# A change to a kernel

A Trainium2 kernel in raw Bass. Each change is traced through the code before it is run; then its result is given, and at the end why.

## The inputs

From the reference program:

~~~python
kernel_name = 'mk_macaron_d1_jaxref_r8_1b28fb'
~~~

The reference program's inputs, by name, type and shape:

~~~text
L0_attn_x: float32 [4, 512, 128]
L0_attn_in_proj_w: float32 [772, 128]
L0_attn_conv_w: float32 [512, 4]
L0_attn_conv_b: float32 [512]
L0_attn_dt_bias: float32 [4]
L0_attn_A_log: float32 [4]
L0_attn_D: float32 [4]
L0_attn_norm_w: float32 [256]
L0_attn_out_proj_w: float32 [128, 256]
L0_attn_ln_w: float32 [128]
L0_attn_ln_b: float32 [128]
L0_ffn_Wr: float32 [128, 8]
L0_ffn_br: float32 [8]
L0_ffn_W1: float32 [8, 128, 512]
L0_ffn_b1: float32 [8, 512]
L0_ffn_W2: float32 [8, 512, 128]
L0_ffn_b2: float32 [8, 128]
~~~

## The kernel

This version passes the check below. Parts that the changes do not touch are left out, as marked.

~~~python
import concourse.bass as bass
from concourse import mybir
from contextlib import ExitStack
F32 = mybir.dt.float32
F16 = mybir.dt.float16
BF16 = mybir.dt.bfloat16
I32 = mybir.dt.int32
U32 = mybir.dt.uint32
ALU = mybir.AluOpType
ACT = mybir.ActivationFunctionType
AX = mybir.AxisListType
ds = bass.ds
P = 128
BATCH, SEQ, D = 4, 512, 128
TOK = BATCH * SEQ
NT = TOK // P
NC = SEQ // P
NE, HID, KTOP = 8, 512, 2
HC = HID // P
NG = KTOP * NT
SLOT_TILES = NG + NE - 1
TRIO = 3
SLOTS = KTOP * TOK
DENSE = SLOTS // P
XG_RING, YS_RING = 8, 12
W1W = HID + HC
W2W = HC * D + 1
INNER, STATE, HEADS, HD, TAPS = 256, 128, 4, 64, 4
CONV = INNER + 2 * STATE
IC = INNER // P
VECS = NE * HC + CONV // P + IC + NE
EPS = 1e-5
LEAST_DECAY = -100.0
RSQRT_SEED = float(0x5F3759DF)
ROUND_TO_P = 1.5 * 2.0 ** 30
MID_PAIR = SLOTS // 2
ROOT_INNER = 16.0
assert ROOT_INNER ** 2 == INNER
Z0, DT0, X0 = 0, INNER, INNER + HEADS
WCOLS = 2 * INNER + 2 * STATE + HEADS
class Steps:
    def __init__(self, engine, sem):
        self.engine, self.sem, self.n = engine, sem, 0
    def done(self, instruction):
        instruction.then_inc(self.sem, 1)
        self.n += 1
    def settle(self):
        self.engine.wait_ge(self.sem, self.n)
    def link(self, instruction):
        self.done(instruction)
        self.settle()
BLOCKS = (2, 3, 0, 1, 4, 5)
def beyond(i, n):
    return not (isinstance(i, int) and i < n)
ARRIVALS = [(t,) for t in range(6)] + [(t, t + 1) for t in range(6, DENSE, 2)]
ARRIVAL_STEP = [t - 2 for t in range(6)] + [4, 5] + [(4 * p + 1) // 3 for p in range(5, DENSE // 2)]
GROUP_OF = [g for g, tiles in enumerate(ARRIVALS) for _ in tiles]
LEAVES = [(t, t + 1) for t in range(0, DENSE - 4, 2)] + [(t,) for t in range(DENSE - 4, DENSE)]
FINAL = ((0, 4), (4, 8), (8, 12), (12, 14), (14, 16))
FIRST_ROW = 5
TURN_AT = (1, 2, 5, 3, 4)
LEAVE_STEP = [tiles[-1] + NE for tiles in LEAVES]
def arrivals_at(step):
    return [g for g, at in enumerate(ARRIVAL_STEP) if at == step]
def leaves_at(step):
    return [m for m, at in enumerate(LEAVE_STEP) if at == step]
def ring_uses(u, ring):
    return len(range(u, DENSE, ring))
def row(tensor, t):
    return tensor[:, ds(t, 1), :].rearrange("p a c -> p (a c)")
def macaron_block(nc, x, in_proj_w, conv_w, conv_b, dt_bias, A_log, D_skip, norm_w, out_proj_w,
                  ln_w, ln_b, Wr, br, W1, b1, W2, b2, out):
    ctx = ExitStack()
    with ctx:
        def sb(name, shape, dt=F32):
            return ctx.enter_context(nc.sbuf_tensor(name, shape, dt))
        def sem(name):
            return ctx.enter_context(nc.semaphore(name))
        X = sb("X", [P, NT, D])
        XN = sb("XN", [P, NT, D])
        XNT = sb("XNT", [P, TOK])
# ... lines 82 to 89 left out
        WT = sb("WT", [P, WCOLS])
# ... lines 91 to 106 left out
        after = sb("after", [P, P])
# ... lines 108 to 159 left out
        XG = sb("XG", [P, XG_RING, D])
# ... lines 161 to 163 left out
        H = [sb(f"H{u}", [P, HC, P]) for u in range(TRIO)]
        YT_all = sb("YT_all", [P, SLOTS + P])
        YS = sb("YS", [P, YS_RING, D])
        Y = YT_all[:, 0:SLOTS].rearrange("p (t k d) -> p t k d", k=KTOP, t=NT)
        Y1, Y2 = Y[:, :, 0, :], Y[:, :, 1, :]
        halves = YT_all[:, 0:SLOTS].rearrange("p (k t d) -> p k t d", k=KTOP, t=NT)
        dtr = sb("dtr", [P, NT, HEADS])
# ... lines 171 to 186 left out
        S = sb("S", [P, INNER])
# ... lines 188 to 192 left out
        O = sb("O", [P, NT, D + 1])
        res, fin = halves[:, 0, :, :], halves[:, 1, :, :]
        PS = [ctx.enter_context(nc.psum_tensor(f"PS{i}", [P, 512], F32)) for i in range(8)]
        xn_dram = nc.dram_tensor("xn_rows", [TOK, D], F32, kind="Internal").ap()
        y_dram = nc.dram_tensor("y_rows", [SLOTS, D], F32, kind="Internal").ap()
# ... lines 198 to 210 left out
        s_wrm = sem("s_wrm")
        s_wrc = sem("s_wrc")
        s_var0 = sem("s_var0")
        s_root0 = sem("s_root0")
        s_root1 = sem("s_root1")
        s_root2 = sem("s_root2")
        s_root3 = sem("s_root3")
        s_var2 = sem("s_var2")
        s_var3 = sem("s_var3")
        s_nmu = sem("s_nmu")
        s_scaled = sem("s_scaled")
        s_added = sem("s_added")
        s_rs = sem("s_rs")
        s_xn = [sem("s_xn_dve"), sem("s_xn_act")]
        s_xnd = sem("s_xnd")
        s_lnT = sem("s_lnT")
        s_xnt = sem("s_xnt")
        s_small = sem("s_small")
        s_gd = sem("s_gd")
        s_ge = sem("s_ge")
        s_picks = sem("s_picks")
        s_cnt = sem("s_cnt")
        s_ob = sem("s_ob")
        s_bf = sem("s_bf")
        s_wide = sem("s_wide")
        s_oa = sem("s_oa")
        s_idp = sem("s_idp")
        s_te = sem("s_te")
        s_rows = sem("s_rows")
        s_start = sem("s_start")
        s_gath = [sem(f"s_gath{u}") for u in range(XG_RING)]
        s_sc = [sem(f"s_sc{u}") for u in range(YS_RING)]
        s_xt = sem("s_xt")
        s_xtc = sem("s_xtc")
        s_w1 = sem("s_w1")
        s_w2 = sem("s_w2")
        s_issued = sem("s_issued")
        s_upa = sem("s_upa")
        s_upb = sem("s_upb")
        s_ra = sem("s_ra")
        s_rb = sem("s_rb")
        s_y = sem("s_y")
        s_ytw = sem("s_ytw")
        s_yo = sem("s_yo")
        s_ysc = sem("s_ysc")
        s_yl = [sem(f"s_yl{g}") for g in range(BATCH)]
        s_gated = sem("s_gated")
        s_comb = sem("s_comb")
        s_comb_pool = sem("s_comb_pool")
        s_out = sem("s_out")
        s_sp = sem("s_sp")
        s_spe = sem("s_spe")
        s_la = sem("s_la")
        s_dec = sem("s_dec")
        s_dece = sem("s_dece")
        s_proj = sem("s_proj")
        s_tap = sem("s_tap")
        s_cv = sem("s_cv")
        s_silu = sem("s_silu")
        s_table = sem("s_table")
        s_segr = sem("s_segr")
        s_tr = sem("s_tr")
        s_trb = sem("s_trb")
        s_seg = sem("s_seg")
        s_bt = sem("s_bt")
        s_es = sem("s_es")
        s_xd = sem("s_xd")
        s_xe = sem("s_xe")
        s_gmm = sem("s_gmm")
        s_mix = sem("s_mix")
        s_yp = sem("s_yp")
        s_u = sem("s_u")
        s_S = sem("s_S")
        s_kept = sem("s_kept")
        s_yt = sem("s_yt")
        s_yT = sem("s_yT")
        s_y2 = sem("s_y2")
        s_sq = sem("s_sq")
        s_sqs = sem("s_sqs")
        s_o = sem("s_o")
        s_oc = sem("s_oc")
        s_lnb = sem("s_lnb")
        block = ctx.enter_context(nc.Block())
        xf = x.rearrange("b s d -> (b s) d").rearrange("(t p) d -> p t d", p=P)
        of = out.rearrange("b s d -> (b s) d").rearrange("(t p) d -> p t d", p=P)
        N_CONST = 10
        QUARTER = NG // 4
        PARTS = (1, 2, 0, 3)
        LOGIT_BANK = (2, 2, 1, 0)
        NORM_BANK = ((3, 4, 5, 6), (3, 4, 5, 3))
        TURN_BANK = (0, 5, 6, 7, 3)
        LAST_BANK = (1, 2, 4, 0, 0)
        EARLIER = NT - NC
        N_PARAMS = 13 + 2 * IC
        WR, PARAMS, WEIGHTS = 16 * 2, 16 * N_PARAMS, 16 * (1 + NE)
        def wait_xn(engine, g):
            if g in (1, 2):
                engine.wait_ge(s_xn[1], NT + g * NC)
            else:
                engine.wait_ge(s_xn[0], NC * (1 if g == 0 else 2))
        def load_outputs(engine, layer, groups):
            for u in range(YS_RING):
                engine.wait_ge(s_sc[u], 16 * ring_uses(u, YS_RING) * (layer + 1))
            rows = y_dram.rearrange("(p t k) d -> p t k d", t=NT, k=KTOP)
            for g in groups:
                tiles = slice(g * NC, (g + 1) * NC)
                engine.dma_start(Y[:, tiles, :, :].rearrange("p t k d -> p (t k d)"),
                                 rows[:, tiles, :, :].rearrange("p t k d -> p (t k d)")).then_inc(s_yl[g], 16)
        @block.sync
        def _(sp_):
            for g in range(BATCH):
                sp_.dma_start(X[:, g * NC:(g + 1) * NC, :], xf[:, g * NC:(g + 1) * NC, :]).then_inc(s_x[g], 16)
            params = [
                (vec_rows[0:NE * HC, :], b1.rearrange("e (c p) -> (e c) p", p=P)),
                (in_rows[:, 0:2, :], in_proj_w[0:INNER, :].rearrange("(c p) d -> p c d", p=P)),
                (in_rows[:, 2:6, :], in_proj_w[INNER:INNER + CONV, :].rearrange("(c p) d -> p c d", p=P)),
                (in_rows_dt[:], in_proj_w[INNER + CONV:INNER + CONV + HEADS, :]),
                (out_rows[:], out_proj_w),
                (cw[:], conv_w.rearrange("(c p) k -> p c k", p=P)),
                (vec_rows[NE * HC:NE * HC + TAPS, :], conv_b.rearrange("(c p) -> c p", p=P)),
                (vec_rows[NE * HC + TAPS:NE * HC + TAPS + IC, :], norm_w.rearrange("(c p) -> c p", p=P)),
                (vec_rows[NE * HC + TAPS + IC:VECS, :], b2),
                (dtb[:], dt_bias.partition_broadcast(P)), (alog[:], A_log.partition_broadcast(P)),
                (lnw[:], ln_w.partition_broadcast(P)), (lnb[:], ln_b.partition_broadcast(P)),
            ]
            params += [(Dch[k * HD:(k + 1) * HD, c:c + 1], D_skip[2 * c + k:2 * c + k + 1].partition_broadcast(HD))
                       for c in range(IC) for k in range(2)]
            assert len(params) == N_PARAMS
            for dst, src in params:
                sp_.dma_start(dst, src).then_inc(s_par, 16)
            for dst, src in (
                (W1S[:, :, 0:HID], W1.rearrange("e d h -> d e h")),
                *((W2S[:, e, 0:HC * D].rearrange("p (c d) -> p c d", c=HC), W2[e].rearrange("(c p) d -> p c d", p=P))
                  for e in range(NE)),
            ):
                sp_.dma_start(dst, src).then_inc(s_w, 16)
            for layer in range(2):
                load_outputs(sp_, layer, range(BATCH))
            for g in range(BATCH):
                if g < BATCH - 1:
                    sp_.wait_ge(s_comb, 2 + g + 1)
                else:
                    sp_.wait_ge(s_comb_pool, 4)
                sp_.dma_start(of[:, g * NC:(g + 1) * NC, :], X[:, g * NC:(g + 1) * NC, :]).then_inc(s_out, 16)
            sp_.wait_ge(s_out, 16 * BATCH)
        def project_bank(n, m):
            return PS[2 + m] if n == 0 and m >= TAPS else PS[m % 2]
        def projected(n, m):
            return (1, 2, 5, 6, 3, 4)[m] if n == 0 else n * 6 + m + 1
        def heads(ap):
            return ap.rearrange("p (h d) -> p h d", h=HEADS)
        def by_chunk(k, q):
            return (decay[:, k, ds(q, 1), :].rearrange("p a h -> p (a h)").unsqueeze(2)
                    .broadcast_to([P, HEADS, HD]))
        @block.gpsimd
        def _(pool):
# ... lines 367 to 370 left out
            st.done(g.memset(centre[:], -1.0 / D))
            st.settle()
            g.affine_select(out=ident[:], in_=ident[:], compare_op=ALU.not_equal, fill=1.0, base=0,
                            pattern=[[-1, P]], channel_multiplier=1).then_inc(s_const, 1)
# ... lines 375 to 381 left out
            st.done(g.memset(ones_bf[:], 1.0))
            st.settle()
            g.affine_select(out=upto[:], in_=upto[:], compare_op=ALU.is_ge, fill=0.0, base=0,
                            pattern=[[1, P]], channel_multiplier=-1).then_inc(s_const, 1)
# ... lines 386 to 398 left out
            def transfer_written(waited=True):
                nonlocal written
                if written and waited:
                    pool.wait_ge(s_issued, written)
                written += 1
            def experts(layer):
                pool.wait_ge(s_xnd, 16 * BATCH * (layer + 1))
                for i in range(DENSE):
# ... lines 407 to 412 left out
                    g.indirect_dma_start(out=XG[:, u, :], out_offset=None, in_=xn_dram,
                                         in_offset=bass.IndirectOffsetOnAxis(ap=rows_in[:, i:i + 1], axis=0),
                                         engine_sem=s_issued
                                         ).then_inc(s_gath[u], 16)
                for m, tiles in enumerate(LEAVES):
                    for i in tiles:
                        u = i % YS_RING
                        if i == tiles[0] or (m % 2 and i < DENSE // 2):
                            pool.wait_ge(s_ysc, layer * len(LEAVES) + m + 1)
                        transfer_written(len(tiles) > 1)
                        g.indirect_dma_start(out=y_dram, in_=YS[:, u, :], in_offset=None,
                                             out_offset=bass.IndirectOffsetOnAxis(ap=rows_out[:, i:i + 1], axis=0),
                                             engine_sem=s_issued
                                             ).then_inc(s_sc[u], 16)
            def add_output(k, g_, gated):
                xb = X[:, g_ * NC:(g_ + 1) * NC, :]
                pool.wait_ge(s_gated, gated)
                return g.tensor_tensor(xb, xb, (Y1, Y2)[k][:, g_ * NC:(g_ + 1) * NC, :], ALU.add)
            def root(out, square, least, lo, hi):
                st.link(g.tensor_scalar(rv[:, lo:hi], square, least, None, ALU.add))
                return g.tensor_tensor(out[:, lo:hi], rv[:, lo:hi], minus_half[:, lo:hi], ALU.pow)
            def root0(k):
                lo, hi = k * NC, (k + 1) * NC
                pool.wait_ge(s_var0, hi)
                root(rs, mv[:, lo:hi, 1], EPS, lo, hi).then_inc(s_root0, 1)
            def join_first():
                st.link(add_output(0, 1, 1))
                add_output(1, 1, 2).then_inc(s_comb_pool, 1)
                root0(0)
                wait_xn(pool, 0)
                st.link(add_output(0, 2, 3))
                add_output(1, 2, 4).then_inc(s_comb_pool, 1)
                root0(1)
                pool.wait_ge(s_comb, 2)
                add_output(1, 3, 5).then_inc(s_comb_pool, 1)
                root0(2)
                root0(3)
            def join_last():
                st.link(add_output(0, 3, 6))
                add_output(1, 3, 7).then_inc(s_comb_pool, 1)
            def mixer():
                def segments(q, u):
                    if beyond(q, 2):
                        pool.wait_ge(s_seg, q - 1)
                    g.tensor_tensor(seg_rhs[u][:], upto[:].unsqueeze(1).broadcast_to([P, HEADS, P]),
                                    row(la, q).unsqueeze(2).broadcast_to([P, HEADS, P]), ALU.mult).then_inc(s_segr, 1)
                def mixing(q, u):
                    pool.wait_ge(s_gmm, q + 1)
                    pool.wait_ge(s_es, q + 1)
                    if beyond(q, 2):
                        pool.wait_ge(s_yp, q - 1)
                    g.tensor_tensor(mix[u][:], eseg[u][:], gm[u][:].unsqueeze(1).broadcast_to([P, HEADS, P]),
                                    ALU.mult).then_inc(s_mix, 1)
                def squares(q, u):
                    pool.wait_ge(s_sq, q + 1)
                    g.tensor_tensor(sq[u][:, 0, :], sq[u][:, 0, :], sq[u][:, 1, :], ALU.add).then_inc(s_sqs, 1)
                pool.wait_ge(s_par, PARAMS)
                def add_bias_ahead(k):
                    for n in (2, 3):
                        wait_xn(pool, n)
                    xb = X[:, k * NC:(k + 1) * NC, :]
                    g.tensor_tensor(xb, xb, lnb[:].unsqueeze(1).broadcast_to([P, NC, D]), ALU.add).then_inc(s_lnb, 1)
                def root1(k):
                    lo, hi = FINAL[k]
                    pool.wait_ge(s_oc, hi)
                    root(rs1, O[:, lo:hi, D], INNER * EPS, lo, hi).then_inc(s_root1, 1)
                def root2(k):
                    lo, hi = FINAL[k]
                    pool.wait_ge(s_root1, k + 1)
                    pool.wait_ge(s_var2, hi)
                    root(rs2, mv2[:, lo:hi, 1], EPS, lo, hi).then_inc(s_root2, 1)
                def root3(k, ready):
                    lo, hi = FINAL[k]
                    pool.wait_ge(s_root2, k + 1)
                    pool.wait_ge(s_var3, ready)
                    root(rs, mv[:, lo:hi, 1], EPS, lo, hi).then_inc(s_root3, 1)
                def weigh(k):
                    fb = fin[:, k * NC:(k + 1) * NC, :]
                    pool.wait_ge(s_scaled, k + 1)
                    st.done(g.tensor_tensor(fb, fb, lnw[:].unsqueeze(1).broadcast_to([P, NC, D]), ALU.mult))
                def add_normed(k):
                    xb = X[:, k * NC:(k + 1) * NC, :]
                    pool.wait_ge(s_lnb, BATCH)
                    st.settle()
                    g.tensor_tensor(xb, xb, fin[:, k * NC:(k + 1) * NC, :], ALU.add).then_inc(s_added, 1)
                for k in range(BATCH):
# ... lines 499 to 552 left out
        def _(pe):
            mm = nc.tensor.matmul
            def keep_busy(n, bank=0):
                for _ in range(n):
                    mm(PS[bank][:, 0:P], ones[:], ones[:], start=True, stop=True)
            def turn(n, g, source):
                for c in range(NC):
                    last = nc.tensor.transpose(PS[NORM_BANK[n][g]][:, c * P:(c + 1) * P], source[:, g * NC + c, :], ident[:])
                last.then_inc(s_lnT, 1)
            def small(n, g, bank, rhs, width):
                pe.wait_ge(s_xnt, BATCH * n + g + 1)
                for t in range(g * NC, (g + 1) * NC):
                    last = mm(bank[:, t * width:(t + 1) * width], XNT[:, t * P:(t + 1) * P], rhs, start=True, stop=True)
                return last
            def logits(n, g):
                last = small(n, g, PS[LOGIT_BANK[g]], WrC[:], NE)
                if g:
                    last.then_inc(s_small, 1)
            def turn_last(k):
                lo, hi = FINAL[k]
                if k < BATCH - 1:
                    pe.wait_ge(s_added, k + 1)
                else:
                    pe.wait_ge(s_xf, hi - EARLIER)
                if k == 0:
                    pe.wait_ge(s_silu, BATCH * 6 - 1)
                for t in range(lo, hi):
                    last = nc.tensor.transpose(PS[TURN_BANK[k]][:, (t - lo) * P:(t - lo + 1) * P], X[:, t, :], ident[:])
                last.then_inc(s_lnT, 1)
            def logits_last(k):
                lo, hi = FINAL[k]
                pe.wait_ge(s_xnt, 2 * BATCH + TURN_AT[k])
                if k == 0:
                    pe.wait_ge(s_silu, BATCH * 6)
                elif k == 2:
                    pe.wait_ge(s_oc, NT)
                for t in range(lo, hi):
                    last = mm(PS[LAST_BANK[k]][:, t * NE:(t + 1) * NE], XNT[:, t * P:(t + 1) * P], WrC[:],
                              start=True, stop=True)
                if k != 3:
                    last.then_inc(s_small, 1)
# ... lines 594 to 607 left out
            def last_logits():
                logits_last(1)
                keep_busy(14)
                turn_last(3)
                turn_last(4)
                logits_last(3)
                logits_last(4)
                turn_last(2)
                logits_last(2)
            def time_project(besides):
                pe.wait_ge(s_yl[0], 16)
                keep_busy(26)
                for k in range(BATCH):
# ... lines 621 to 636 left out
            def weights():
                pe.wait_ge(s_par, PARAMS)
                for c in range(4):
                    nc.tensor.transpose(PS[6][:, c * P:(c + 1) * P], in_rows[:, c, :], ident[:])
                for c in range(2):
                    nc.tensor.transpose(PS[7][:, c * P:(c + 1) * P], in_rows[:, 4 + c, :], ident[:])
                nc.tensor.transpose(PS[7][:, 256:256 + HEADS], in_rows_dt[:], ident[0:HEADS, 0:HEADS])
                nc.tensor.transpose(PS[7][:, 260:260 + VECS], vec_rows[:], ident[0:VECS, 0:VECS])
                for c in range(IC):
                    last = nc.tensor.transpose(PS[5][:, c * P:(c + 1) * P], out_rows[:, c * P:(c + 1) * P], ident[:])
                last.then_inc(s_prep, 1)
# ... lines 648 to 664 left out
                def arrive(g):
                    if G0 + g:
                        pe.wait_ge(s_xtc, G0 + g)
                    for k, i in enumerate(ARRIVALS[g]):
                        u = i % XG_RING
                        pe.wait_ge(s_gath[u], 16 * (layer * ring_uses(u, XG_RING) + i // XG_RING + 1))
                        last = nc.tensor.transpose(PS[0][:, k * P:(k + 1) * P],
                                                   XG[:, u, :], ident[:])
                    last.then_inc(s_xt, 1)
# ... lines 674 to 687 left out
                def down(j):
                    w = j % TRIO
                    pe.wait_ge(s_w2, B0 + j + 1)
                    pe.wait_ge(s_ra, B0 + j + 1)
                    pe.wait_ge(s_rb, B0 + j + 1)
                    if B0 + j >= 2:
                        pe.wait_ge(s_ytw, B0 + j - 1)
                    for c in range(HC):
                        last = mm(PS[1 + 6 * (j % 2)][:, 0:P], W2B[w][:, c * D:(c + 1) * D], H[w][:, c, :],
                                  start=(c == 0), stop=(c == HC - 1))
                    last.then_inc(s_y, 1)
                def leave(m):
                    pe.wait_ge(s_ytw, B0 + min(LEAVES[m][-1] + NE, SLOT_TILES))
                    if L0 + m:
                        pe.wait_ge(s_ysc, L0 + m)
                    for k, i in enumerate(LEAVES[m]):
                        last = nc.tensor.transpose(PS[6][:, k * P:(k + 1) * P],
                                                   YT_all[:, i * P:(i + 1) * P], ident[:])
                    last.then_inc(s_yo, 1)
# ... lines 707 to 718 left out
            def mixer():
                def project(n, m):
                    k = BLOCKS[m]
                    if m == 0 and not beyond(n, 1):
                        pe.wait_ge(s_xnt, BATCH + 1)
                    if 2 <= m and (n or m < TAPS):
                        pe.wait_ge(s_cv, n * TAPS + (m - 1))
                    elif beyond(n, 1):
                        pe.wait_ge(s_silu, n * 6 - 1 + m)
                    w0 = X0 + k * P if k < TAPS else Z0 + (k - TAPS) * P
                    mm(project_bank(n, m)[:], WT[:, w0:w0 + P], XNT[:, ds(n * SEQ, SEQ)], start=True,
                       stop=True).then_inc(s_proj, 1)
                def segments(q, u):
                    pe.wait_ge(s_segr, q + 1)
                    if beyond(q, 1):
                        pe.wait_ge(s_es, q)
                    mm(PS[5][:], after[:], seg_rhs[u][:].rearrange("p h t -> p (h t)"), start=True,
                       stop=True).then_inc(s_seg, 1)
                def batch(b, last_batch=False):
                    first = isinstance(b, int) and b == 0
                    def s1(c):
                        q = b * NC + c
                        tile = slice(c * P, (c + 1) * P)
                        if c == 0:
                            pe.wait_ge(s_silu, 6 if first else b * 6 + TAPS)
                        if c >= 2:
                            pe.wait_ge(s_xe, b * (NC - 1) + (c - 1))
# ... lines 746 to 792 left out
                    def s3(c):
                        q = b * NC + c
                        pe.wait_ge(s_yt, q + 1)
                        if not (first and c == 0):
                            pe.wait_ge(s_y2, q)
                        if c + 1 < NC - 1:
                            pe.wait_ge(s_S, b * (NC - 1) + (c + 2))
                        for i in range(IC):
                            last = nc.tensor.transpose(PS[7][:, i * P:(i + 1) * P], yt[c % 2][:, i * P:(i + 1) * P], ident[:])
                        last.then_inc(s_yT, 1)
# ... lines 803 to 837 left out
                def project_out(q, c):
                    pe.wait_ge(s_y2, q + 1)
                    if beyond(q, 1):
                        pe.wait_ge(s_oc, q)
                    for i in range(IC):
                        mm(PS[4][:, 0:D], y2T[:, c, i, :], WoT[:, i, :], start=(i == 0), stop=(i == IC - 1))
                    pe.wait_ge(s_sqs, q + 1)
                    mm(PS[4][:, D:D + 1], sq[c % 2][:, 0, :], ones[:, 0:1], start=True, stop=True).then_inc(s_o, 1)
# ... lines 846 to 862 left out
        def _(act):
            A = nc.scalar.activation
            st = Steps(act, s_act)
            def apply(n, tiles):
                for t in tiles:
                    A(XN[:, t, :], X[:, t, :], ACT.Identity, bias=shift[:, t:t + 1],
                      scale=rs[:, t:t + 1]).then_inc(s_xn[1], 1)
            def store(n, g):
                act.wait_ge(s_xn[1], (n // 2) * (NT + 2 * NC) + (g + 1) * NC)
                act.dma_start(xn_dram.rearrange("(p t) d -> p t d", p=P)[:, g * NC:(g + 1) * NC, :],
                              XN[:, g * NC:(g + 1) * NC, :]).then_inc(s_xnd, 16)
            def turned(n, g):
                act.wait_ge(s_lnT, BATCH * n + g + 1)
                A(XNT[:, g * SEQ:(g + 1) * SEQ], PS[NORM_BANK[n][g]][:], ACT.Copy).then_inc(s_xnt, 1)
            def first_logits():
                for g in range(BATCH):
                    turned(0, g)
                    if g == 1:
                        act.wait_ge(s_wrm, 1)
                        A(WrC[:], PS[1][:, 0:NE], ACT.Copy).then_inc(s_wrc, 1)
                act.wait_ge(s_rs, 1)
                for g in range(BATCH):
                    apply(0, range(g * NC, (g + 1) * NC))
                    if g:
                        store(0, g - 1)
                store(0, BATCH - 1)
# ... lines 889 to 901 left out
            def turned_last(k):
                lo, hi = FINAL[k]
                act.wait_ge(s_lnT, 2 * BATCH + TURN_AT[k])
                A(XNT[:, lo * P:hi * P], PS[TURN_BANK[k]][:, 0:(hi - lo) * P], ACT.Copy).then_inc(s_xnt, 1)
            def normed(k):
                act.wait_ge(s_nmu, k + 1)
                for t in range(*FINAL[k]):
                    last = A(fin[:, t, :], res[:, t, :], ACT.Identity, bias=nmu[:, t:t + 1], scale=rs2[:, t:t + 1])
                    if t < FINAL[k][1] - 1:
                        st.done(last)
                last.then_inc(s_scaled, 1)
            def last_rows(k):
                act.wait_ge(s_rs, 3 + TURN_AT[k])
                apply(2, range(*FINAL[k]))
# ... lines 916 to 945 left out
            def experts(layer):
# ... lines 947 to 957 left out
                def weights_of(j):
                    w = j % TRIO
                    e = act.value_load(te_i[0:1, j:j + 1], min_val=0, max_val=NE - 1)
                    if B0 + j >= TRIO:
                        act.wait_ge(s_upb, B0 + j - TRIO + 1)
                        act.wait_ge(s_ra, B0 + j - TRIO + 1)
                        act.wait_ge(s_rb, B0 + j - TRIO + 1)
                    A(W1B[w][:], W1S[:, ds(e, 1), :].rearrange("p a h -> p (a h)"), ACT.Copy).then_inc(s_w1, 1)
                def relu(j):
                    w = j % TRIO
                    act.wait_ge(s_upb, B0 + j + 1)
                    act.wait_ge(s_w1, B0 + j + 1)
                    if B0 + j >= TRIO:
                        act.wait_ge(s_y, B0 + j - TRIO + 1)
                    for c in range(2):
                        last = A(H[w][:, 2 + c, :], PS[4 + j % 2][:, c * P:(c + 1) * P], ACT.Relu,
                                 bias=W1B[w][:, HID + 2 + c:HID + 3 + c])
                    last.then_inc(s_rb, 1)
                def copy_out(m):
                    act.wait_ge(s_yo, L0 + m + 1)
                    tiles = LEAVES[m]
                    for i in tiles:
                        u = i % YS_RING
                        if layer * DENSE + i >= YS_RING:
                            act.wait_ge(s_sc[u], 16 * (layer * ring_uses(u, YS_RING) + i // YS_RING))
                    u, n = tiles[0] % YS_RING, len(tiles)
                    A(YS[:, u:u + n, :].rearrange("p t d -> p (t d)"), PS[6][:, 0:n * P],
                      ACT.Copy).then_inc(s_ysc, 1)
# ... lines 986 to 997 left out
            def gated(layer, g, k):
                act.wait_ge(s_yl[g], 16 * (layer + 1))
                Yk = (Y1, Y2)[k]
                for t in range(g * NC, (g + 1) * NC):
                    last = A(Yk[:, t, :], Yk[:, t, :], ACT.Copy, scale=gate[:, k, t:t + 1])
                    if t < (g + 1) * NC - 1:
                        st.done(last)
                last.then_inc(s_gated, 1)
            def mixer():
                def tap(n, m):
                    k = BLOCKS[m]
                    act.wait_ge(s_proj, projected(n, m))
                    if beyond(n, 1):
                        act.wait_ge(s_silu, n * 6 - 6 + (m + 1))
                    A(acc[m][:], PS[m % 2][:], ACT.Identity, bias=cb[:, k:k + 1],
                      scale=cw[:, k, TAPS - 1:TAPS]).then_inc(s_tap, 1)
                def silu(n, m):
                    if m < TAPS:
                        act.wait_ge(s_cv, n * TAPS + (m + 1))
                        if beyond(n, 1):
                            act.wait_ge(s_yp, n * NC)
                        A(conv[BLOCKS[m]][:], acc[m][:], ACT.Silu).then_inc(s_silu, 1)
                    else:
                        act.wait_ge(s_proj, projected(n, m))
                        A(gz[:, m - TAPS, ds(n * NC, NC), :].rearrange("p c t -> p (c t)"), project_bank(n, m)[:],
                          ACT.Silu).then_inc(s_silu, 1)
                def decays(q, u):
                    act.wait_ge(s_seg, q + 1)
                    if beyond(q, 2):
                        act.wait_ge(s_mix, q - 1)
                    A(eseg[u][:].rearrange("p h t -> p (h t)"), PS[5][:], ACT.Exp).then_inc(s_es, 1)
                def copy_out(q):
                    act.wait_ge(s_o, q + 1)
                    A(row(O, q), PS[4][:, 0:D + 1], ACT.Copy).then_inc(s_oc, 1)
                def load_table(function):
                    A(spare[:], ones[:, 0:1], function).then_inc(s_table, 1)
                def batch(b, last_batch=False):
                    first = isinstance(b, int) and b == 0
                    def copy_b(c):
                        act.wait_ge(s_trb, b * (NC - 1) + (c + 1))
                        if c >= 2:
                            act.wait_ge(s_u, b * (NC - 1) + (c - 1))
                        elif not first:
                            act.wait_ge(s_u, b * (NC - 1))
                        A(btok[c % 2][:], PS[4][:, 2 * P:3 * P], ACT.Copy).then_inc(s_bt, 1)
                    def squares(c):
                        q = b * NC + c
                        act.wait_ge(s_y2, q + 1)
                        if not (first and c < 2):
                            act.wait_ge(s_o, q - 1)
                        A(sq[c % 2][:], y2T[:, c, :, :], ACT.Square).then_inc(s_sq, 1)
# ... lines 1049 to 1114 left out
        def _(dve):
            v = nc.vector
            st = Steps(dve, s_dve)
            side = Steps(dve, s_side)
            def rsqrt(r, val, tmp, besides=None):
                k = 0
                def link(instruction):
                    nonlocal k
                    st.done(instruction)
                    if besides:
                        besides(k)
                        k += 1
                    st.settle()
                link(v.tensor_scalar(r.bitcast(I32), val.bitcast(I32), -0.5, RSQRT_SEED, ALU.mult, ALU.add))
                for _ in range(3):
                    link(v.tensor_tensor(tmp, r, r, ALU.mult))
                    link(v.scalar_tensor_tensor(out=tmp, in0=tmp, scalar=-0.5, in1=val, op0=ALU.mult, op1=ALU.mult))
                    link(v.scalar_tensor_tensor(out=r, in0=tmp, scalar=1.5, in1=r, op0=ALU.add, op1=ALU.mult))
            def in_turn(action, tiles):
                return lambda k: action(tiles[k]) if k < len(tiles) else None
            def statistics(src, t):
                side.done(v.bn_stats(stats[:, t, :], src[:, t, :]))
            def scales(lo, hi, besides=None):
                side.settle()
                for t in range(lo, hi):
                    st.done(v.bn_aggr(mv[:, t, :], stats[:, t, :]))
                st.settle()
                st.link(v.tensor_scalar(rv[:, lo:hi], mv[:, lo:hi, 1], EPS, None, ALU.add))
                rsqrt(rs[:, lo:hi], rv[:, lo:hi], rt[:, lo:hi], besides)
            def input_statistics(k):
                if k:
                    dve.wait_ge(s_comb_pool, k)
                else:
                    dve.wait_ge(s_comb, 1)
                for t in range(k * NC, (k + 1) * NC):
                    statistics(X, t)
                side.settle()
                for t in range(k * NC, (k + 1) * NC):
                    v.bn_aggr(mv[:, t, :], stats[:, t, :]).then_inc(s_var0, 1)
            def norm(k):
                dve.wait_ge(s_root0, k + 1)
                dve.wait_ge(s_xnd, 16 * BATCH)
                for t in range(k * NC, (k + 1) * NC):
                    v.tensor_scalar(XN[:, t, :], X[:, t, :], mv[:, t, 0:1], rs[:, t:t + 1],
                                    ALU.subtract, ALU.mult).then_inc(s_xn[0], 1)
            def input_shift(k):
                dve.wait_ge(s_root0, k + 1)
                minus_mean(k * NC, (k + 1) * NC)
            def parameters():
                dve.wait_ge(s_par, PARAMS)
                dve.wait_ge(s_w1s, 1)
                for c in range(IC):
                    st.done(v.tensor_scalar(diagD[:, c, :], ident[:], Dch[:, c:c + 1], None, ALU.mult))
                st.settle()
            def logits(ready, bank, lo, hi):
                dve.wait_ge(s_small, ready)
                st.link(v.tensor_tensor(lg[:, lo:hi, :],
                                        PS[bank][:, lo * NE:hi * NE].rearrange("p (t e) -> p t e", e=NE),
                                        rs[:, lo:hi].unsqueeze(2).broadcast_to([P, hi - lo, NE]), ALU.mult))
                st.link(v.tensor_tensor(lg[:, lo:hi, :], lg[:, lo:hi, :],
                                        BrS[:].unsqueeze(1).broadcast_to([P, hi - lo, NE]), ALU.add))
            def best(t):
                side.done(v.max(top[:, t, :], lg[:, t, :]))
            def which(lo, hi):
                side.settle()
                for t in range(lo, hi):
                    st.done(v.max_index(topi[:, t, :], top[:, t, :], lg[:, t, :]))
            def minus_mean(lo, hi):
                v.scalar_tensor_tensor(out=shift[:, lo:hi], in0=mv[:, lo:hi, 0], scalar=-1.0, in1=rs[:, lo:hi],
                                       op0=ALU.mult, op1=ALU.mult).then_inc(s_rs, 1)
            def route(layer):
                v.tensor_tensor(gd[:], top[:, :, 1], top[:, :, 0], ALU.subtract).then_inc(s_gd, 1)
                st.settle()
                st.link(v.tensor_copy(topf[:], topi[:, :, 0:KTOP]))
                for k in range(KTOP):
                    st.done(v.tensor_tensor(pick[:, k, :, :], iota_e[:].unsqueeze(2).broadcast_to([P, NE, NT]),
                                            topf[:, :, k].unsqueeze(1).broadcast_to([P, NE, NT]), ALU.is_equal))
                st.settle()
                v.tensor_tensor(picks_bf[:].rearrange("p (e t) -> p e t", e=NE), pick[:, 0, :, :], pick[:, 1, :, :],
                                ALU.add).then_inc(s_picks, 1)
# ... lines 1195 to 1199 left out
                for k in range(KTOP):
                    st.done(v.tensor_tensor(slot_pick[:, k, :, :], pick[:, k, :, :], slot_all[:], ALU.mult))
                st.settle()
                st.link(v.tensor_reduce(slot[:], slot_pick[:].rearrange("p k e t -> p k t e"), AX.X, ALU.add))
                slots = slot[:].rearrange("p k t -> p (k t)")
                st.link(v.tensor_scalar(slot_r[:], slots, -(P - 1) / 2, ROUND_TO_P, ALU.add, ALU.add))
                st.done(v.tensor_scalar(a_f[:], slot_r[:], ROUND_TO_P, 1.0 / P, ALU.subtract, ALU.mult))
                v.scalar_tensor_tensor(out=b_f[:], in0=slot_r[:], scalar=ROUND_TO_P, in1=slots,
                                       op0=ALU.subtract, op1=ALU.subtract).then_inc(s_bf, 1)
                st.settle()
                dve.wait_ge(s_bf, layer + 1)
                dve.wait_ge(s_iota, 1)
# ... lines 1212 to 1216 left out
                for part in PARTS:
                    own = slice(part * QUARTER, (part + 1) * QUARTER)
                    if part:
                        dve.wait_ge(s_wide, 3 * layer + part)
                        wide = b_wide[:, own, :]
                    else:
                        wide = b_f[:, own].unsqueeze(2).broadcast_to([P, QUARTER, P])
                    v.tensor_tensor(onehot_b[:, own, :], iota_n[:].unsqueeze(1).broadcast_to([P, QUARTER, P]), wide,
# ... lines 1225 to 1252 left out
                dve.wait_ge(s_w, WEIGHTS)
                dve.wait_ge(s_te, layer + 1)
                dve.wait_ge(s_w1s, 1)
                def copy_xt(g):
                    dve.wait_ge(s_xt, G0 + g + 1)
                    lo, n = ARRIVALS[g][0], len(ARRIVALS[g])
                    v.tensor_copy(XT_all[:, lo * P:(lo + n) * P],
                                  PS[0][:, 0:n * P]).then_inc(s_xtc, 1)
                def relu(j):
                    w = j % TRIO
                    dve.wait_ge(s_upa, B0 + j + 1)
                    dve.wait_ge(s_w1, B0 + j + 1)
                    if B0 + j >= TRIO:
                        dve.wait_ge(s_y, B0 + j - TRIO + 1)
                    for c in range(2):
                        last = v.tensor_scalar(H[w][:, c, :], PS[2 + j % 2][:, c * P:(c + 1) * P],
                                               W1B[w][:, HID + c:HID + c + 1], 0.0, ALU.add, ALU.max)
                    last.then_inc(s_ra, 1)
                def add_bias(j):
                    w = j % TRIO
                    start = dve.value_load(start_i[0:1, j:j + 1], min_val=0, max_val=SLOTS)
                    dve.wait_ge(s_y, B0 + j + 1)
                    if B0 + j:
                        dve.wait_ge(s_ytw, B0 + j)
                    v.tensor_scalar(YT_all[:, ds(start, P)], PS[1 + 6 * (j % 2)][:, 0:P], W2B[w][:, HC * D:W2W], None,
                                    ALU.add).then_inc(s_ytw, 1)
                def second_weights_of(j):
                    w = j % TRIO
                    e = dve.value_load(te_i[0:1, j:j + 1], min_val=0, max_val=NE - 1)
                    if B0 + j >= TRIO:
                        dve.wait_ge(s_y, B0 + j - TRIO + 1)
                        dve.wait_ge(s_ytw, B0 + j - TRIO + 1)
                    v.tensor_copy(W2B[w][:], W2S[:, ds(e, 1), :].rearrange("p a d -> p (a d)")).then_inc(s_w2, 1)
                for j in range(TRIO):
                    second_weights_of(j)
                for step in range(-2, SLOT_TILES):
                    if 0 <= step + 1 < SLOT_TILES:
                        relu(step + 1)
                    for g in arrivals_at(step):
                        copy_xt(g)
                    if step >= 0:
                        add_bias(step)
                        if step + TRIO < SLOT_TILES:
                            second_weights_of(step + TRIO)
            def combine(layer, g):
                first_choice(layer, g)
                side.settle()
                for t in range(g * NC, (g + 1) * NC):
                    last = add_choice(1, Y2, t)
                last.then_inc(s_comb, 1)
            def add_choice(k, Yk, t):
                return v.scalar_tensor_tensor(out=X[:, t, :], in0=Yk[:, t, :], scalar=gate[:, k, t:t + 1],
                                              in1=X[:, t, :], op0=ALU.mult, op1=ALU.add)
            def first_choice(layer, g):
                dve.wait_ge(s_yl[g], 16 * (layer + 1))
                for t in range(g * NC, (g + 1) * NC):
                    side.done(add_choice(0, Y1, t))
            def time_steps(besides):
                def link(instruction):
                    st.done(instruction)
                    besides()
                    st.settle()
                dve.wait_ge(s_small, 4)
                st.link(v.tensor_tensor(dtr[:], PS[2][:, 0:NT * HEADS].rearrange("p (t h) -> p t h", h=HEADS),
                                        dtb[:].unsqueeze(1).broadcast_to([P, NT, HEADS]), ALU.add))
                v.scalar_tensor_tensor(out=sp[0][:], in0=dtr[:], scalar=-1.0, in1=dtr[:], op0=ALU.mult,
                                       op1=ALU.max).then_inc(s_sp, 1)
                dve.wait_ge(s_spe, 1)
                e, z, z2, p = sp[1][:], sp[2][:], sp[3][:], sp[4][:]
                st.link(v.tensor_scalar(z2, e, 2.0, None, ALU.add))
                st.link(v.reciprocal(z, z2))
                st.link(v.tensor_tensor(z, z, e, ALU.mult))
                st.link(v.tensor_tensor(z2, z, z, ALU.mult))
                st.link(v.tensor_scalar(p, z2, 1.0 / 17, None, ALU.mult))
                for k in (15, 13, 11, 9, 7, 5, 3):
                    link(v.scalar_tensor_tensor(out=p, in0=p, scalar=1.0 / k, in1=z2, op0=ALU.add, op1=ALU.mult))
                st.link(v.scalar_tensor_tensor(out=p, in0=p, scalar=1.0, in1=z, op0=ALU.add, op1=ALU.mult))
                st.link(v.tensor_scalar(z, dtr[:], 0.0, None, ALU.max))
                st.link(v.scalar_tensor_tensor(out=dt[:], in0=p, scalar=2.0, in1=z, op0=ALU.mult, op1=ALU.add))
                dve.wait_ge(s_w1s, 1)
                st.link(v.tensor_tensor(la[:], dt[:], expA[:].unsqueeze(1).broadcast_to([P, NT, HEADS]), ALU.mult))
                v.tensor_scalar(la[:], la[:], -1.0, LEAST_DECAY, ALU.mult, ALU.max).then_inc(s_la, 1)
            def residual(k):
                dve.wait_ge(s_root1, k + 1)
                for t in range(*FINAL[k]):
                    side.done(v.scalar_tensor_tensor(out=res[:, t, :], in0=O[:, t, 0:D], scalar=rs1[:, t:t + 1],
                                                     in1=XN[:, t, :], op0=ALU.mult, op1=ALU.add))
            def inner_statistics(k):
                side.settle()
                for t in range(*FINAL[k]):
                    side.done(v.bn_stats(stats2[:, t, :], res[:, t, :]))
                side.settle()
                for t in range(*FINAL[k]):
                    v.bn_aggr(mv2[:, t, :], stats2[:, t, :]).then_inc(s_var2, 1)
            def negative_mean(k):
                lo, hi = FINAL[k]
                dve.wait_ge(s_root2, k + 1)
                v.scalar_tensor_tensor(out=nmu[:, lo:hi], in0=mv2[:, lo:hi, 0], scalar=-1.0, in1=rs2[:, lo:hi],
                                       op0=ALU.mult, op1=ALU.mult).then_inc(s_nmu, 1)
            def weigh(k):
                dve.wait_ge(s_var2, FINAL[k][1])
                for t in range(*FINAL[k]):
                    side.done(v.scalar_tensor_tensor(out=fin[:, t, :], in0=res[:, t, :], scalar=mv2[:, t, 0:1],
                                                     in1=lnw[:], op0=ALU.subtract, op1=ALU.mult))
            def add_normed(k):
                side.settle()
                dve.wait_ge(s_root2, k + 1)
                dve.wait_ge(s_lnb, BATCH)
                for t in range(*FINAL[k]):
                    v.scalar_tensor_tensor(out=X[:, t, :], in0=fin[:, t, :], scalar=rs2[:, t:t + 1], in1=X[:, t, :],
                                           op0=ALU.mult, op1=ALU.add).then_inc(s_xf, 1)
            def outer_statistics(k):
                if k < BATCH - 1:
                    dve.wait_ge(s_added, k + 1)
                else:
                    dve.wait_ge(s_xf, FINAL[k][1] - EARLIER)
                for t in range(*FINAL[k]):
                    statistics(X, t)
                side.settle()
                for t in range(*FINAL[k]):
                    v.bn_aggr(mv[:, t, :], stats[:, t, :]).then_inc(s_var3, 1)
            def shifts(k):
                dve.wait_ge(s_root3, TURN_AT[k])
                minus_mean(*FINAL[k])
            def choose(ready, bank, lo, hi):
                logits(ready, bank, lo, hi)
                for t in range(lo, hi):
                    best(t)
# ... lines 1381 to 1404 left out
            def mixer():
                def by_head(tensor, q):
                    return row(tensor, q).unsqueeze(2).broadcast_to([P, HEADS, HD])
                def tap(n, m, j):
                    back = TAPS - 1 - j
                    if j == 0:
                        dve.wait_ge(s_tap, n * TAPS + (m + 1))
                    else:
                        side.settle()
                    last = v.scalar_tensor_tensor(out=acc[m][:, back:SEQ], in0=PS[m % 2][:, 0:SEQ - back],
                                                  scalar=cw[:, BLOCKS[m], j:j + 1], in1=acc[m][:, back:SEQ],
                                                  op0=ALU.mult, op1=ALU.add)
                    if j < TAPS - 2:
                        side.done(last)
                    else:
                        last.then_inc(s_cv, 1)
                def taps(n, m):
                    for j in range(TAPS - 1):
                        tap(n, m, j)
                def batch(b, last_batch=False):
# ... lines 1425 to 1446 left out
                    def d2(c, between):
# ... lines 1448 to 1455 left out
                        if c < NC - 1:
                            dve.wait_ge(s_u, b * (NC - 1) + (c + 1))
                            if c:
                                dve.wait_ge(s_kept, b * (NC - 2) + c)
                                v.tensor_tensor(S[:], S_kept[:], PS[7][:, INNER:2 * INNER], ALU.add).then_inc(s_S, 1)
                            else:
                                v.tensor_copy(S[:], PS[7][:, INNER:2 * INNER]).then_inc(s_S, 1)
                        if not (first and c < 2):
                            dve.wait_ge(s_yT, q - 1)
                        if c:
                            st.settle()
                            v.tensor_tensor(yt[u][:], yi[:], PS[6][:, 0:INNER], ALU.add).then_inc(s_yt, 1)
                        else:
                            v.tensor_copy(yt[u][:], PS[6][:, 0:INNER]).then_inc(s_yt, 1)
                        between(2)
                    def d3(c):
                        q = b * NC + c
                        dve.wait_ge(s_yT, q + 1)
                        if c == 0:
                            dve.wait_ge(s_silu, (b + 1) * 6)
                        if not first:
                            dve.wait_ge(s_o, q - NC + 1)
                        v.tensor_tensor(y2T[:, c, :, :], PS[7][:, 0:INNER].rearrange("p (i t) -> p i t", i=IC),
                                        gz[:, :, ds(q, 1), :].rearrange("p i a t -> p i (a t)"), ALU.mult).then_inc(s_y2, 1)
                    d1(0)
                    for c in range(NC):
# ... lines 1482 to 1487 left out
                        elif (b, c) == (3, 1):
                            negative_mean(1)
                        d2(c, (lambda k: None) if last_batch or c == NC - 1 else (lambda k: tap(b + 1, c, k)))
                        if c and c < NC - 1:
                            d3(c - 1)
# ... lines 1493 to 1515 left out
                rest = list(range(TAPS - 1))
                time_steps(lambda: tap(0, 3, rest.pop(0)) if rest else None)
                assert not rest
                for b in range(BATCH):
                    batch(b, b == BATCH - 1)
            def on_arrival(t):
                if t % NC == 0:
                    dve.wait_ge(s_x[t // NC], 16)
                statistics(X, t)
# ... lines 1525 to 1540 left out
            first_choice(0, 3)
            side.settle()
            dve.sem_inc(s_comb, 1)
            norm(0)
            input_statistics(1)
# ... lines 1546 to 1554 left out
_INS = ["L0_attn_x", "L0_attn_in_proj_w", "L0_attn_conv_w", "L0_attn_conv_b", "L0_attn_dt_bias", "L0_attn_A_log",
        "L0_attn_D", "L0_attn_norm_w", "L0_attn_out_proj_w", "L0_attn_ln_w", "L0_attn_ln_b", "L0_ffn_Wr", "L0_ffn_br",
        "L0_ffn_W1", "L0_ffn_b1", "L0_ffn_W2", "L0_ffn_b2"]
def kernel(**inputs):
# ... lines 1559 to 1564 left out
    for name in _INS:
        a = _np.ascontiguousarray(inputs[name])
        arrays[f"in_{name}"] = a
        args.append(nc.dram_tensor(f"in_{name}", a.shape, _mybir.dt.from_np(a.dtype), kind="ExternalInput").ap())
    out = nc.dram_tensor("out_x", (BATCH, SEQ, D), F32, kind="ExternalOutput").ap()
    macaron_block(nc, *args, out)
    r = _run(nc, [arrays], core_ids=[0])
    return r.results[0]["out_x"]
~~~

## The check

Each version is built for the chip and then run in the instruction-level simulator with its race detector on. The run must end, and the outputs must be finite and agree with the reference within bounds. A version can fail by a data race, a semaphore race, a deadlock, NaN or inf, wrong values, a read of memory that it has not written, or a refusal by the build. The simulator fills memory that was never written with NaN and refuses most reads of bytes that still belong to an earlier tile.

## Change 1, to the kernel above

~~~diff
--- before.py
+++ after.py
@@ -313,9 +313,10 @@
                 engine.wait_ge(s_sc[u], 16 * ring_uses(u, YS_RING) * (layer + 1))
             rows = y_dram.rearrange("(p t k) d -> p t k d", t=NT, k=KTOP)
             for g in groups:
-                tiles = slice(g * NC, (g + 1) * NC)
-                engine.dma_start(Y[:, tiles, :, :].rearrange("p t k d -> p (t k d)"),
-                                 rows[:, tiles, :, :].rearrange("p t k d -> p (t k d)")).then_inc(s_yl[g], 16)
+                for h in range(2 if g == 0 else 1):
+                    tiles = slice(g * NC + 2 * h, g * NC + 2) if g == 0 and h == 0 else slice(g * NC + 2 * h, (g + 1) * NC)
+                    engine.dma_start(Y[:, tiles, :, :].rearrange("p t k d -> p (t k d)"),
+                                     rows[:, tiles, :, :].rearrange("p t k d -> p (t k d)")).then_inc(s_yl[g], 16)
         @block.sync
         def _(sp_):
             for g in range(BATCH):
@@ -1295,6 +1296,19 @@
                         if step + TRIO < SLOT_TILES:
                             second_weights_of(step + TRIO)
             def combine(layer, g):
+                if g == 0:
+                    for h in range(2):
+                        dve.wait_ge(s_yl[0], 32 * layer + 16 * (h + 1))
+                        for t in range(2 * h, 2 * h + 2):
+                            side.done(add_choice(0, Y1, t))
+                        side.settle()
+                        for t in range(2 * h, 2 * h + 2):
+                            last = add_choice(1, Y2, t)
+                            if t < NC - 1:
+                                side.done(last)
+                    side.settle()
+                    last.then_inc(s_comb, 1)
+                    return
                 first_choice(layer, g)
                 side.settle()
                 for t in range(g * NC, (g + 1) * NC):
~~~

### Trace

1. The diff has two hunks.
 - Hunk 1, `load_outputs` on the sync queue: for g = 0 the single load of four tiles becomes two loads. Each ends in `.then_inc(s_yl[g], 16)`. It touches Y (a view of YT_all), y_dram and s_yl[0].
 - Hunk 2, `combine` on the Vector engine: a g == 0 branch with two waits on s_yl[0], eight `add_choice` calls on X, Y1, Y2 and gate, increments of the `side` semaphore, and one increment of s_comb.

2. Slices of hunk 1. NC = 4.
 - For g = 0, h = 0: `slice(g * NC + 2 * h, g * NC + 2)` is 0:2.
 - For g = 0, h = 1: the other arm gives 2:4.
 - For g = 1, `range(1)` gives only h = 0, so the slice is 4:8; for g = 3 it is 12:16.

 All sixteen tiles are covered once. Source and destination use the same `tiles`, so the shapes agree: 128 partitions by 2·2·128 = 512 fp32 for each half. Within a partition both sides are contiguous, since rows is `(p t k) d` with t, k and d innermost. The two destinations are columns 0 to 511 and 512 to 1023 of YT_all, which are disjoint. Addresses and bounds hold.

3. Semaphore totals. Before the change, s_yl[0] gained 16 per layer; now it gains 32: 32 after layer 0 and 64 after layer 1. The new waits are `dve.wait_ge(s_yl[0], 32 * layer + 16 * (h + 1))`: 16 and 32 for layer 0, 48 and 64 for layer 1. Every value is reachable, so these waits cannot starve. Groups 1 to 3 still gain 16 per layer and are awaited at `16 * (layer + 1)`.

4. Other users of s_yl[0]. `gated` and `first_choice` wait for `16 * (layer + 1)` on s_yl[g]. The printed calls of `add_output` cover g = 1, 2 and 3, and `first_choice(0, 3)` covers g = 3. The calls of `gated`, and of `combine` itself, are in left-out lines, so which g they pass is not shown. On the PE, `time_project` has `pe.wait_ge(s_yl[0], 16)`, followed by `keep_busy(26)`. That wait used to stand for the whole group-0 load; now it sits halfway through a total of 32. The printed instruction after it multiplies `ones` only, and the rest of that function is left out.

5. Question: does `s_yl[0] >= 16` mean that the first half has landed? The sync queue issues, for layer 0, the waits on s_sc, then load h = 0, then load h = 1, with no wait between them. Both are in flight together and both add to s_yl[0]. Each destination spans 128 partitions, so k = 16: each load is spread over sixteen DMA engines, and each engine posts +1 when its own share has landed. The Trainium skill's DMA page says that the sixteen engines finish independently, and that with two DMAs in flight on one semaphore a lower threshold can pass before the earlier one has fully landed, because the later one's early completions fill the count.

 Concretely: fifteen engines finish their share of h = 0, engine 15 is late, and engine 0 has also finished its share of h = 1. The count is 15 + 1 = 16, the Vector wait passes, and partitions 92 to 95 and 124 to 127 of tiles 0 and 1 may not be written. `side.done(add_choice(0, Y1, t))` for t = 0 and 1 then reads Y1[:, 0:2] on those partitions. Nothing in the branch waits further before that read: the wait for 32 comes only at h = 1, after both choices of tiles 0 and 1 have been issued.

6. Could issue order on the one sync queue rescue it? No. The same page says that completion is not FIFO per issuing engine and that nothing orders DMAs across the sixteen engines. The s_sc waits order the scatters before both loads, but not one load before the other. So the threshold 16 can be met by increments of either load, and it does not identify the first. At layer 1 the threshold 48 has the same defect: the base of 32 is settled by layer 0's second wait, but 16 more can come from a mixture of the two new loads.

7. Contrast with waits that count several DMAs on one semaphore. `dve.wait_ge(s_xnd, 16 * BATCH)` and `pe.wait_ge(s_par, PARAMS)` wait for the full sum of what was issued, where the mixture does not matter. The gathers have one s_gath semaphore per ring slot. The h = 1 waits (32, 64) are likewise full sums and are sound. Only the partial thresholds 16 and 48, together with PE's 16 from step 4, stand in the middle of two outstanding increments.

8. The arithmetic of the new branch. For h = 0: choice 0 of tiles 0 and 1, `side.settle()`, choice 1 of tiles 0 and 1, both with `side.done`. For h = 1: choice 0 of tiles 2 and 3, a settle that also covers the preceding choice-1 writes, then choice 1 of tile 2 with `side.done` and of tile 3 without. The read of X[:, t, :] after its own write is separated by the settle, so the same-engine read-after-write is covered. Each tile gets both choices once, and operands and dtypes are those of the existing `add_choice`.

9. The tail: `side.settle()` follows the tile-3 instruction in the queue, and then `last.then_inc(s_comb, 1)` attaches the increment to that instruction. Question: could the settle wait for tile 3 and hang? The side count excludes it, since `if t < NC - 1` is false at t = 3, so side.n is reached by tile 2's completion. The increment of s_comb remains one per call, and tile 3 comes last on the Vector queue, which is strict FIFO. The settle placed after it blocks nothing needed by `sp_.wait_ge(s_comb, 2 + g + 1)`. No deadlock arises here.

10. Reuse across layers: Y's bytes are in YT_all, which layer 1's `add_bias` overwrites. By then the wait for 32 has been executed in layer 0's `combine`, so both layer-0 loads have landed. That closes any leftover-load overlap on the Vector queue.

11. Weighing. Slices, totals, arithmetic and the s_comb count hold. The fault is that two unordered loads increment s_yl[0] while DVE waits at 16 (and later 48), and PE waits at 16. Stale tiles 0 and 1, or an overlap of the load's write with `add_choice`'s read, are consequences that depend on timing; the ambiguous wait itself is there on every schedule. Since the wait at 16 is met before any dependent read executes, the forecast is a semaphore race, with a data race on Y[:, 0:2] as the nearest alternative.

Verdict before the run: it fails with a semaphore race (chance of passing: 5 in 100).

### Result

The version failed with a semaphore race.

~~~text
SemaphoreRace: DVE (I-8709) waits for semaphore $180 s_yl0 >= 16, which can be met by SP (I-94) (incremented it to 16) and also by SP (I-95) (incremented it to 32): on hardware the wait may pass after either.
~~~

## Trying a fix

Steps 4 to 6 found it: SP's I-94 and I-95 are the two group-0 loads, and DVE's I-8709 waits for s_yl0 >= 16 between them. The first half needs its own semaphore; the waits at 48 on DVE and 16 on PE share the slip.

~~~diff
--- before.py
+++ after.py
@@ -255,4 +255,5 @@
         s_ysc = sem("s_ysc")
         s_yl = [sem(f"s_yl{g}") for g in range(BATCH)]
+        s_yfirst = sem("s_yfirst")
         s_gated = sem("s_gated")
         s_comb = sem("s_comb")
@@ -317,5 +318,5 @@
                     tiles = slice(g * NC + 2 * h, g * NC + 2) if g == 0 and h == 0 else slice(g * NC + 2 * h, (g + 1) * NC)
                     engine.dma_start(Y[:, tiles, :, :].rearrange("p t k d -> p (t k d)"),
-                                     rows[:, tiles, :, :].rearrange("p t k d -> p (t k d)")).then_inc(s_yl[g], 16)
+                                     rows[:, tiles, :, :].rearrange("p t k d -> p (t k d)")).then_inc(s_yfirst if g == 0 and h == 0 else s_yl[g], 16)
         @block.sync
         def _(sp_):
@@ -617,4 +618,5 @@
                 logits_last(2)
             def time_project(besides):
+                pe.wait_ge(s_yfirst, 16)
                 pe.wait_ge(s_yl[0], 16)
                 keep_busy(26)
@@ -1299,5 +1301,5 @@
                 if g == 0:
                     for h in range(2):
-                        dve.wait_ge(s_yl[0], 32 * layer + 16 * (h + 1))
+                        dve.wait_ge((s_yfirst, s_yl[0])[h], 16 * (layer + 1))
                         for t in range(2 * h, 2 * h + 2):
                             side.done(add_choice(0, Y1, t))
~~~

Each semaphore now gains 16 per layer from one load, so 16 and 32 each name one transfer; layer 1's loads follow the scatters that depend on layer 0's combine. PE again waits for all four tiles. The risks are one more semaphore, and a left-out wait on s_yl[0] that needs the first half; the Pool and ACT users likely concern groups 1 to 3. A pass is likely. Chance of passing: 88 in 100.

The patched version passed the check.

The patch cures the fault. The run confirms the three edits and the added PE wait together, none of them alone, and the patched version was not run on a chip. The change's split on DVE stays; PE waits for both halves, as it waited for the whole load before.

The forecast's "Pool and ACT users" is not borne out for Pool in the printed lines: `add_output` waits on s_gated, and no printed Pool line waits on `s_yl`. That ACT's calls skip group 0 remains a guess at left-out lines. That layer 1's loads follow layer 0's `combine` also rests partly on left-out lines.

## Why change 1 failed

For a wait for at least a count, an increment that it does not count is safe when ordered after the wait or after the increments that it does count. The second load's was ordered after neither. The message and the Trainium skill's DMA page decide this. Before the change, one load per `s_yl[g]` per layer gave 16 one source.

A chip can be harmed: the DMA page reports stale reads measured on trn2 from two DMAs sharing a semaphore, so `add_choice` for tiles 0 and 1 could read Y before it lands.

The trace in hindsight. The trace's forecast was right. Step 5 decided it, with the tally 15 + 1 = 16, and step 6 closed the rescue by queue order. The recounts in steps 2 and 3 hold: 32 and 64 in total, waits 16, 32, 48, 64, and 512 fp32 in each half.

Step 4 rested partly on left-out lines, since the calls of `gated` and `combine` are not printed. Step 10 did too, because it takes layer 0's `combine` for g = 0 as called. The result settles the doubt about the DVE wait at 16. It names neither 48 nor the PE's `pe.wait_ge(s_yl[0], 16)`. In the patched version PE waits on two semaphores, each raised by one half's load.

To carry over. When one DMA is split into several that are waited for separately, check that each wait names a semaphore only that DMA can raise to the awaited value; a shared semaphore is also sound where each increment that the wait does not count is ordered after the wait or after the increments that it counts, as at the full sum of all increments in flight.
